# A change to a kernel

A Trainium2 kernel in raw Bass. Each change is traced through the code before it is run; then its result is given, and at the end why.

## The inputs

From the reference program:

~~~python
kernel_name = 'mk_decoder_postln_d2_seqx_r8_714a7e'
~~~

The reference program's inputs, by name, type and shape:

~~~text
x: float32 [8, 128, 256]
ctx_2048: float32 [8, 128, 256]
fside_S2_0: float32 [128]
L0_attn_w_qkv: float32 [256, 6144]
L0_attn_w_o: float32 [2048, 256]
L0_xattn_ssm_kernel: float32 [16, 256]
L0_xattn_D: float32 [16]
L0_ffn_gate: float32 [256, 32]
L0_ffn_gate_up_proj: float32 [32, 256, 192]
L0_ffn_down_proj: float32 [32, 96, 256]
L1_attn_wq: float32 [256, 256]
L1_attn_wk: float32 [64, 256]
L1_attn_wv: float32 [64, 256]
L1_attn_wo: float32 [256, 256]
L1_xattn_k: float32 [16, 256]
L1_ffn_Wg: float32 [704, 256]
L1_ffn_Wu: float32 [704, 256]
L1_ffn_Wd: float32 [256, 704]
L1_ffn_Wr: float32 [8, 256]
L1_ffn_Ag: float32 [8, 16, 256]
L1_ffn_Bg: float32 [8, 704, 16]
L1_ffn_Au: float32 [8, 16, 256]
L1_ffn_Bu: float32 [8, 704, 16]
L1_ffn_Ad: float32 [8, 16, 704]
L1_ffn_Bd: float32 [8, 256, 16]
~~~

## The kernel

This version passes the check below. Parts that the changes do not touch are left out, as marked.

~~~python
from contextlib import ExitStack
import concourse.bass as bass
from concourse import mybir
F32 = mybir.dt.float32
F32R = mybir.dt.float32r
BF16 = mybir.dt.bfloat16
U32 = mybir.dt.uint32
ALU = mybir.AluOpType
ACT = mybir.ActivationFunctionType
AX = mybir.AxisListType.X
P = 128
B, S, D = 8, 128, 256
DK = D // P
TOK = B * S
HALF = TOK // 2
# ... lines 16 to 20 left out
NQ, NKV, HD = 32, 8, 8
# ... lines 22 to 39 left out
Q_W, Q_WS, K_W, K_WS, V_W, O_W = 0, D, 2 * D, 3 * D, 4 * D, 4 * D + NKV * HD
Q_COLS = O_W + D
C_ID, C_COS, C_SIN, C_CAUSAL, C_HQ = 0, P, 2 * P, 3 * P, 4 * P
# ... lines 43 to 83 left out
def decoder_layers(nc, x_nat, x_t, ctx_t, w_attn0, wo_attn0, toep0, skip0, w_res, w_moe, w_down0, sel3, w_attn1, toep1, bias1,
                   w_ffn1, w_low, sel_low, w_bd, consts, out):
    with ExitStack() as ctx:
        def sb(name, shape, dt=F32):
            return ctx.enter_context(nc.sbuf_tensor(name, shape, dt))
        def sem(name):
            return ctx.enter_context(nc.semaphore(name))
        bank = ctx.enter_context(nc.psum_tensor("bank", [P, 8, 512], F32))
        xN = sb("xN", [P, B, D])
        rN = sb("rN", [P, B, D])
        xT = sb("xT", [P, DK, TOK])
# ... lines 95 to 98 left out
        agh = sb("agh", [P, DK, 2 * P], F32R)
        agl = sb("agl", [P, DK, 2 * P], F32R)
        bd = sb("bd", [P, D])
        ring = sb("ring", [P, 2, A_WO])
        outring = sb("outring", [P, 2, D])
        ringh = sb("ringh", [P, 2, A_WO], F32R)
        ringl = sb("ringl", [P, 2, A_WO], F32R)
# ... lines 106 to 111 stand in the diff
        ident = cst[:, C_ID:C_ID + P]
        lowraw = sb("lowraw", [P, 2, LOW])
        SF = sb("SF", [P, 2, 512])
        HB = sb("HB", [P, 2, 512])
        m1 = sb("m1", [P, B])
        r1 = sb("r1", [P, B])
# ... lines 118 to 127 left out
        hbase = [[xT[:, f // 2, (f % 2) * 512:(f % 2 + 1) * 512] for f in range(4)], [HB[:, f, :] for f in range(2)]]
        hbase[0] += [rN[:, 2 * f:2 * f + 2, :].rearrange("p a d -> p (a d)") for f in range(2)]
        hbase[1] += [lowraw[:, 0, f * 512:(f + 1) * 512] for f in range(4)]
        with ExitStack() as last_stage:
# ... lines 132 to 145 left out
            wrep = [rN[:, B // 2:B, :].rearrange("p n (c r) -> p (n c) r", r=RANK), wrep1[:]]
        with ExitStack() as first_stages:
            def sb_first(name, shape, dt=F32R):
                return first_stages.enter_context(nc.sbuf_tensor(name, shape, dt))
            sb_first("arena_start", [P, SHARED - 4 * HALF], F32)
            HTh = sb_first("HTh", [P, 2, HALF])
            HTl = sb_first("HTl", [P, 2, HALF])
# ... lines 153 to 158 left out
        cT = sb("cT", [P, DK, B, S])
        wq1 = sb("wq1", [P, DK, Q_COLS])
# ... lines 161 to 221 left out
        x_in = sem("x_in")
        xt_in = [sem("xt_in0"), sem("xt_in1")]
        first_in = [sem("first_q"), sem("first_k")]
        const_in = sem("const_in")
# ... lines 226 to 256 left out
        out0_banks = sem("out0_banks")
        sum_done = sem("sum_done")
        ln_var = sem("ln_var")
        ln_sd = sem("ln_sd")
        ln_scale = sem("ln_scale")
        ln_x0 = sem("ln_x0")
# ... lines 263 to 265 left out
        xt_act = sem("xt_act")
# ... lines 267 to 317 left out
        wo_done = sem("wo_done")
        wo_added = sem("wo_added")
# ... lines 320 to 352 left out
        dve_chain = sem("dve_chain")
# ... lines 354 to 367 left out
        def _(sp):
            def load_x(j):
                half = slice(j * HALF, (j + 1) * HALF)
                sp.dma_start(xT[:, :, half], x_t[:, half].rearrange("(k p) t -> p k t", p=P)).then_inc(xt_in[j], 16)
# ... lines 372 to 388 left out
            sp.dma_start(cst[:], consts).then_inc(const_in, 16)
            sp.dma_start(dskip[:], skip0.partition_broadcast(P)).then_inc(skip0_in, 16)
            sp.dma_start(xN[:], x_nat).then_inc(x_in, 16)
            sp.dma_start(cT[:], ctx_t.rearrange("(k p) b s -> p k b s", p=P)).then_inc(ctx_in, 16)
            sp.dma_start(wres[:], w_res).then_inc(wres_in, 16)
            sp.dma_start(wq1[:], w_attn1).then_inc(wq1_in, 16)
# ... lines 395 to 414 left out
            def load_factors(n):
                if n >= 3:
                    sp.wait_ge(h_done, 2 * n - 4)
                for e in range(n * P // INTER, (n * P + P - 1) // INTER + 1):
                    first, end = max(0, e * INTER - n * P), min(P, (e + 1) * INTER - n * P)
# ... lines 420 to 459 left out
            sp.wait_ge(ln_x0, 24)
            sp.dma_start(out[:, B // 2:B, :], xN[:, B // 2:B, :]).then_inc(out_done, 16)
            for first, end, _ in LAST_UNITS:
                sp.wait_ge(ln_x1, 20 + end)
                sp.dma_start(out[:, first:end, :], xN[:, first:end, :]).then_inc(out_done, 16)
            sp.wait_ge(out_done, 16 * (1 + len(LAST_UNITS)))
        @block.gpsimd
        def _(pool):
# ... lines 468 to 475 left out
            for part in range(3):
                pool.wait_ge(hi_first, part + 1)
                cols = slice(part * D, (part + 1) * D)
# ... lines 479 to 495 left out
            def conv_products(layer, h, slot, left, right):
                pool.wait_ge(conv_done, count(2 * (CH * layer + h - 1)))
                for m in range(DK):
                    a = left[:, m, :, bass.ds(CI * h, CI)].unsqueeze(2).broadcast_to([P, B, CI, CI])
                    c = right[:, m, :, bass.ds(CI * h, CI)].unsqueeze(3).broadcast_to([P, B, CI, CI])
                    o = pairs[layer][:, slot, m, :].rearrange("p (b j i) -> p b j i", b=B, j=CI)
                    pool.tensor_tensor(o, a, c, ALU.mult).then_inc(kv_done, 1)
            xTv = xT[:].rearrange("p k (b s) -> p k b s", b=B)
            def conv_fix(h, slot):
                pool.wait_ge(toep_in[slot], 4 * (h - slot) + 16)
                pool.wait_ge(diag_done, h + 1)
                pool.tensor_tensor(toep[:, slot, 0:P], toep[:, slot, 0:P], diag[:, slot, :], ALU.add)\
# ... lines 508 to 513 left out
            for h in range(CH):
                if h == 2:
                    pool.wait_ge(xt_act, 4)
# ... lines 517 to 521 left out
            split_moe(1, 1)
            pool.wait_ge(wq1_in, 16)
            keys = [wq1[:, k, K_W:V_W].rearrange("p (g q d) -> p g q d", q=REP, d=HD)[:, :, 0, :] for k in range(DK)]
            def compact(w):
                return w[:, K_W:K_W + P].rearrange("p (g d) -> p g d", d=HD)
            for k in range(DK):
                pool.tensor_copy(wqh[k][:, 0:2 * D], wq1[:, k, 0:2 * D])
# ... lines 529 to 534 stand in the diff
            pool.tensor_copy(identb[:], ident).then_inc(const_conv, 1)
            def routed(k):
                n, j = DOWN_ORDER[k] // 2, DOWN_ORDER[k] % 2
                pool.wait_ge(route_in[n % 3], 32 * (n // 3 + 1))
                pool.wait_ge(gu_done, DOWN_ORDER[k] + 1)
                if k >= 2:
                    pool.wait_ge(hl_done, k - 1)
                pool.tensor_tensor(HT[:, k % 2, :], H1[:, DOWN_ORDER[k] % LAG, :], factors[:, n % 3, j * HALF:(j + 1) * HALF],
                                   ALU.mult).then_inc(h_done, 1)
# ... lines 544 to 574 left out
            hq = cst[:, C_HQ:C_HQ + REP].unsqueeze(2).broadcast_to([P, REP, S])
            def rotate(g):
                r, j = g % 2, g // 2
                pool.wait_ge(rope_done, tabled("q", j, r, 1))
                b = slice(4 * j, 4 * j + 4)
                pool.tensor_tensor(TC[:, 0, r, b, :], TC[:, 0, r, b, :], TS[:, 0, r, b, :], ALU.add)\
                    .then_inc(rot_done, 1)
            def spread(b, r):
# ... lines 583 to 586 left out
                pool.tensor_tensor(ke[:, n % 4, :, :], TC[:, 1, r, b, :].unsqueeze(1).broadcast_to([P, REP, S]), hq,
                                   ALU.mult).then_inc(ke_done, 1)
            for r in range(2):
                ins = pool.tensor_tensor(choose[r].rearrange("p (m q d) -> p m q d", m=4, d=HD),
                                   ident[:, 32 * r:32 * r + 32].rearrange("p (m d) -> p m d", m=4).unsqueeze(2)
# ... lines 592 to 619 left out
            pool.wait_ge(xt_act, 16)
# ... lines 621 to 623 left out
            def scaled_products(m, j):
                batches = slice(j * B // 2, (j + 1) * B // 2)
                return pool.tensor_tensor(bx1v[:, m, batches, :], bx1[:, m, batches, :], xTv[:, m, batches, :], ALU.mult)
            def skip_products(m, j):
                sk = skr[:, m, j * CH * B // 2:(j + 1) * CH * B // 2].unsqueeze(2).broadcast_to([P, CH * B // 2, CI])
                batches = slice(j * B // 2, (j + 1) * B // 2)
# ... lines 630 to 663 left out
            for m in range(TOP1):
                pool.wait_ge(mask_evac, m + 1)
                for c in range(2 - m):
                    half = slice(c * HALF, (c + 1) * HALF)
                    for w in range(2):
                        pool.wait_ge(a_lo, 2 * c + w + 1)
                        pool.tensor_tensor(am[:, w, m, 1, half], ahl[:, w, 1, half].bitcast(F32), maskT[:, m, half],
                                           ALU.mult).then_inc(am_lo, 1)
            split_ffn1(2, 0)
            for q in range(TOP1):
                pool.wait_ge(picked, q + 1)
                pool.tensor_copy(wrep[q], (hit1, rest1)[q][:].rearrange("p b e -> p (b e)").unsqueeze(2)
                                 .broadcast_to([P, B * NE1, RANK])).then_inc(wrep_done, 1)
# ... lines 677 to 679 left out
        def _(act):
            for part, arrived in enumerate((first_in[0], first_in[1], ring_in[0])):
                act.wait_ge(arrived, 16)
                cols = slice(part * D, (part + 1) * D)
                act.activation(ringh[:, 0, cols], ring[:, 0, cols], ACT.Copy).then_inc(hi_first, 1)
            def evac_q(h, slot, j):
                first = isinstance(h, int) and h == 0
                act.wait_ge(proj_done, FIRST.index(j) + 1 if first else 6 * h + 1 + j)
# ... lines 688 to 690 left out
            def evac_v(h, slot, j):
                first = isinstance(h, int) and h == 0
                act.wait_ge(proj_done, FIRST.index(4 + j) + 1 if first else 6 * h + 5 + j)
                act.wait_ge(vc_done, count(2 * (h - 1)))
                act.activation(VT[:, slot, j * HALF:(j + 1) * HALF], bank[:, FIRST_BANKS[4 + j] if first else j, :], ACT.Copy)\
                    .then_inc(act_evac, 1)
            def exps(h, j):
                act.wait_ge(nmax_done, 2 * h + j + 1)
                act.wait_ge(el_done, count(2 * (h - 1) + j + 1))
                for b in range(4 * j, 4 * j + 4):
                    ins = act.activation(E[:, b * S:(b + 1) * S], bank[:, 2 + j, (b % 4) * S:(b % 4 + 1) * S], ACT.Exp,
                                         bias=nmax[:, b:b + 1], scale=DH ** -0.5, accum_out=rowsum[:, b:b + 1])
                ins.then_inc(exp_done, 1)
            def high_e(h, j):
                act.wait_ge(en_done, 2 * h + j + 1)
                act.wait_ge(csum_done, count(2 * (h - 1) + j + 1))
                half = slice(j * HALF, (j + 1) * HALF)
                act.activation(Eh[:, half], E[:, half], ACT.Copy).then_inc(eh_done, 1)
            def high_v(h, j):
                act.wait_ge(vc_done, 2 * h + j + 1)
                act.wait_ge(out0_done, h)
                half = slice(j * HALF, (j + 1) * HALF)
                act.activation(VTch[:, half], VTc[:, half], ACT.Copy).then_inc(vh_done, 1)
            def high_out(n, slot, used, at):
                act.wait_ge(outring_in[slot], 8 * (n - slot) + 16)
                act.wait_ge(used, at)
                act.activation(outh[:, slot, :], outring[:, slot, :], ACT.Copy).then_inc(wo_hi, 1)
# ... lines 718 to 740 left out
            act.wait_ge(const_in, 16)
            for h in range(4):
                act.activation(diag[:, h, :], ident, ACT.Identity, scale=dskip[:, h:h + 1]).then_inc(diag_done, 1)
            two_at_a_time(act, NH, head)
            def evac_keys(j, r):
                act.wait_ge(qkv_psum, made("s", j, r))
# ... lines 747 to 753 stand in the diff
                    act.activation(sd[:, half], mv[:, half, 1], ACT.Sqrt, bias=eps[:, 0:1]).then_inc(ln_sd, 1)
                deviations(lead)
                act.wait_ge(ln_scale, layer_norm + 1)
                for i in range(B // 2):
                    b = lead * B // 2 + i
                    x = bank[:, 4 + b // 2, (b % 2) * D:(b % 2 + 1) * D] if summed else rN[:, b, :]
                    act.activation(xN[:, b, :], x, ACT.Identity, bias=shift[:, i:i + 1],
                                   scale=rstd[:, b:b + 1]).then_inc(ln_x0, 1)
                deviations(1 - lead)
                if not turn:
                    return
                for n, (k, j) in enumerate(((0, 0), (1, 0), (0, 1), (1, 1))):
                    if n == 2 and layer_norm == 2:
# ... lines 767 to 774 stand in the diff
            def skip_diagonal(h):
# ... lines 776 to 782 stand in the diff
            def silu(i):
                act.wait_ge(g_done, i + 1)
                if i >= 2:
                    act.wait_ge(gu_done, i - 1)
                act.activation(SG[:, i % 2, :], bank[:, 3 * (i % 2), :], ACT.Silu).then_inc(silu_done, 1)
            def evac_router():
                act.wait_ge(rwt_psum, 1)
                act.activation(rwT[:, HALF:TOK], bank[0:NE0, 7, :], ACT.Copy).then_inc(rwt_done, 1)
            def high_half(i):
# ... lines 792 to 794 left out
                act.activation(HTh[:, i % 2, :], HT[:, i % 2, :], ACT.Copy).then_inc(hh_done, 1)
            def high_down(n):
                if n < 2:
                    high_out(NH + n, n % 2, out0_banks, 4)
# ... lines 799 to 802 left out
            act.activation(logitT, bank[:, 6, 0:2 * S], ACT.Copy).then_inc(lt_evac, 1)
# ... lines 804 to 817 left out
            norm_and_turn(2, high=True)
            def evac_pt(t):
# ... lines 820 to 822 left out
                act.activation(PT[t % 8], bank[:, 6 + t % 2, :], ACT.Copy).then_inc(turned_out, 1)
            def evac_y(n):
# ... lines 825 to 827 left out
                act.activation(SF[:, n % 2, :], bank[:, value_bank(n), :], ACT.Copy).then_inc(y_evac, 1)
            def evac_pair(q):
                act.wait_ge(y_psum, q + 1)
                if q >= 2:
                    act.wait_ge(wo_done, q - 1)
                act.activation(yT[q % 2].rearrange("p k b t -> p (k b t)"), bank[:, 5 + q // 3, :], ACT.Copy).then_inc(yt_evac, 1)
# ... lines 834 to 851 left out
            act.activation(sd[:, 0:B // 2], mv[:, 0:B // 2, 1], ACT.Sqrt, bias=eps[:, 0:1]).then_inc(ln_sd, 1)
            evac_pair(3)
            act.wait_ge(ln_scale, 4)
            for b in range(B // 2):
                act.activation(xN[:, b, :], rN[:, b, :], ACT.Identity, bias=shift[:, b:b + 1],
                               scale=rstd[:, b:b + 1]).then_inc(ln_x0, 1)
            act.wait_ge(ln_var, 8)
            act.activation(sd[:, B // 2:B], mv[:, B // 2:B, 1], ACT.Sqrt, bias=eps[:, 0:1]).then_inc(ln_sd, 1)
            for n, (k, j) in enumerate(((0, 0), (1, 0), (0, 1), (1, 1))):
                act.wait_ge(xt_psum, 12 + n + 1)
                act.activation(xT[:, k, j * HALF:(j + 1) * HALF], bank[:, 2 * k + j, :], ACT.Copy).then_inc(xt_act, 1)
# ... lines 863 to 873 left out
            def high_hidden(j):
# ... lines 875 to 877 left out
                act.activation(HSh[:, j % 4, :], HS[:, j % 4, :], ACT.Copy).then_inc(h_hi, 1)
            act.wait_ge(l1_psum, 1)
            act.activation(HS[:, 3, 0:2 * S], bank[:, 4, 2 * S:4 * S], ACT.Copy).then_inc(l1_evac, 1)
# ... lines 881 to 884 left out
            for m in range(TOP1):
                act.wait_ge(mask_psum, 2 * m + 2)
                act.activation(maskT[:, m, :], bank[:, 6 + m, :].bitcast(BF16), ACT.Copy).then_inc(mask_evac, 1)
# ... lines 888 to 894 left out
            for n in range(4):
                c, q = 1 - n // 2, n % 2
                act.wait_ge(wt_psum, n + 1)
                act.activation(WT[:, q, c * HALF:(c + 1) * HALF], bank[:, q, :], ACT.Copy).then_inc(wt_evac, 1)
            def last_deviations(n, first, end):
                act.wait_ge(ln_var, 11 + n)
                act.activation(sd[:, first:end], mv[:, first:end, 1], ACT.Sqrt, bias=eps[:, 0:1]).then_inc(ln_sd, 1)
            last_deviations(0, B // 2, B)
            act.wait_ge(ln_scale, 6)
            for b in range(B // 2, B):
                act.activation(xN[:, b, :], rN[:, b, :], ACT.Identity, bias=shift[:, b - B // 2:b - B // 2 + 1],
                               scale=rstd[:, b:b + 1]).then_inc(ln_x0, 1)
# ... lines 907 to 909 left out
        def _(dve):
            chained = [0]
            def link(ins):
                chained[0] += 1
                ins.then_inc(dve_chain, 1)
                dve.wait_ge(dve_chain, chained[0])
            for j in range(2):
                half = slice(j * HALF, (j + 1) * HALF)
                dve.wait_ge(xt_in[j], 16)
                for k in range(DK):
                    dve.tensor_copy(xTh[:, k, half], xT[:, k, half]).then_inc(x_high, 1)
# ... lines 921 to 925 left out
            dve.memset(eps[:], EPS).then_inc(eps_set, 1)
            dve.wait_ge(vn_ones, 1)
            dve.tensor_copy(ones[:], Vn[:, 0:P]).then_inc(ones_done, 1)
            def evac_k(h, slot, j):
                first = isinstance(h, int) and h == 0
                dve.wait_ge(proj_done, FIRST.index(2 + j) + 1 if first else 6 * h + 3 + j)
                dve.wait_ge(s_done, count(2 * (h - 1)))
                dve.tensor_copy(KT[:, slot, j * HALF:(j + 1) * HALF], bank[:, FIRST_BANKS[2 + j] if first else j, :]).then_inc(dve_evac, 1)
            def row_max(h, j):
# ... lines 935 to 938 left out
                dve.tensor_scalar(nmax[:, 4 * j:4 * j + 4], mx[:, 4 * j:4 * j + 4], -(DH ** -0.5), None, ALU.mult)\
                    .then_inc(nmax_done, 1)
            def recip(h, j):
                dve.wait_ge(exp_done, 2 * h + j + 1)
                dve.reciprocal(rinv[:, 4 * j:4 * j + 4], rowsum[:, 4 * j:4 * j + 4]).then_inc(rinv_done, 1)
                dve.wait_ge(rinv_done, 2 * h + j + 1)
                e = E[:, j * HALF:(j + 1) * HALF].rearrange("p (b k) -> p b k", b=4)
                dve.tensor_tensor(e, e, rinv[:, 4 * j:4 * j + 4].unsqueeze(2).broadcast_to([P, 4, S]), ALU.mult)\
                    .then_inc(en_done, 1)
            def low_e(h, j):
                dve.wait_ge(eh_done, 2 * h + j + 1)
                half = slice(j * HALF, (j + 1) * HALF)
                dve.tensor_tensor(El[:, half], E[:, half], Eh[:, half].bitcast(F32), ALU.subtract)\
                    .then_inc(el_done, 1)
            def low_v(h, j):
                dve.wait_ge(vh_done, 2 * h + j + 1)
                half = slice(j * HALF, (j + 1) * HALF)
                dve.tensor_tensor(VTcl[:, half], VTc[:, half], VTch[:, half].bitcast(F32), ALU.subtract)\
# ... lines 957 to 961 left out
            def scale_v(h, slot, j):
# ... lines 963 to 965 left out
                dve.tensor_tensor(VTc[:, j * HALF:(j + 1) * HALF], bank[:, 2 + j, :],
                                  VT[:, slot, j * HALF:(j + 1) * HALF], ALU.mult).then_inc(vc_done, 1)
# ... lines 968 to 983 left out
                    evac_k(h + 1, 1 - slot, 1)
                low_v(h, 0)
                scale_v(h, slot, 1)
                low_v(h, 1)
            evac_k(0, 0, 0)
            evac_k(0, 0, 1)
# ... lines 990 to 1019 stand in the diff
                                             bank[:, first_bank + q, :].rearrange("p (b d) -> p b d", b=2),
                                             xN[:, 2 * q:2 * q + 2, :], ALU.add)
                def statistics(j):
                    for b in range(4 * j, 4 * j + 4):
                        ins = dve.bn_stats(st[:, b, :], rN[:, b, :])
                    link(ins)
                    for b in range(4 * j, 4 * j + 4):
                        ins = dve.bn_aggr(mv[:, b, :], st[:, b, :])
                    ins.then_inc(ln_var, 1)
                def deviation_inverse(j):
                    half = slice(4 * j, 4 * j + 4)
                    dve.wait_ge(ln_sd, 2 * layer_norm + (j != lead) + 1)
                    link(dve.reciprocal(rstd[:, half], sd[:, half]))
                add(2 * lead)
                link(add(2 * lead + 1))
                statistics(lead)
                if not apart:
                    add(2 - 2 * lead)
                    link(add(3 - 2 * lead))
                deviation_inverse(lead)
                dve.scalar_tensor_tensor(shift[:], mv[:, 4 * lead:4 * lead + 4, 0], -1.0, rstd[:, 4 * lead:4 * lead + 4],
                                         ALU.mult, ALU.mult).then_inc(ln_scale, 1)
                if apart:
                    add(2 - 2 * lead)
                    link(add(3 - 2 * lead))
                statistics(1 - lead)
                deviation_inverse(1 - lead)
                for b in range(4 - 4 * lead, B - 4 * lead):
                    dve.scalar_tensor_tensor(xN[:, b, :], rN[:, b, :], mv[:, b, 0:1], rstd[:, b:b + 1].broadcast_to([P, D]),
                                             ALU.subtract, ALU.mult).then_inc(ln_x1, 1)
            def split_x(n_split, j):
                for k in range(DK):
                    dve.wait_ge(xt_high, 4 * n_split + 2 * j + k + 1)
# ... lines 1053 to 1059 stand in the diff
                    dve.wait_ge(conv_done, s + 1)
                    dve.wait_ge(osum_done, count(s - 1))
                    g = gate[:, l, :, bass.ds(CI * h, CI)].unsqueeze(2).broadcast_to([P, B, CI, CI])
                    dve.tensor_tensor(prod[:, l, :].rearrange("p (b j i) -> p b j i", b=B, j=CI),
                                      bank[:, 2 * slot + l, :].rearrange("p (b j i) -> p b j i", b=B, j=CI),
                                      g, ALU.mult).then_inc(prod_done, 1)
                for l in range(DK):
                    s = 2 * (CH * layer + h) + l
                    dve.wait_ge(prod_done, s + 1)
                    dve.tensor_reduce(oT[:, l, :, bass.ds(CI * h, CI)],
                                      prod[:, l, :].rearrange("p (b j i) -> p b j i", b=B, j=CI), AX, ALU.add)\
                        .then_inc(osum_done, 1)
            xTv = xT[:].rearrange("p k (b s) -> p k b s", b=B)
            dve.wait_ge(xt_act, 4)
# ... lines 1074 to 1076 left out
            norm_summed(1, ot_psum, [1, 2, 3, 4])
            for j in range(2):
                split_x(0, j)
            def chosen(values, n, top, mask, scratch, between=None):
                for b in range(B):
                    ins = dve.max(top8[:, b, :], values[:, b, :])
                link(ins)
# ... lines 1084 to 1087 left out
                link(ins)
                link(dve.tensor_copy(idxf[:], idx8[:]))
                iota = cst[:, C_IOTA:C_IOTA + n].unsqueeze(1).broadcast_to([P, B, n])
                for r in range(top):
# ... lines 1092 to 1095 left out
                    at = idxf[:, :, r:r + 1].broadcast_to([P, B, n])
                    link(dve.tensor_tensor(scratch if r else mask, iota, at, ALU.is_equal))
                    if r:
                        link(dve.tensor_tensor(mask, mask, scratch, ALU.add))
            dve.wait_ge(logit_done, 1)
            lg = bank[:, 4, 0:B * NE0].rearrange("p (b e) -> p b e", b=B)
            link(dve.tensor_reduce(m1[:], lg, AX, ALU.max))
            dve.tensor_tensor(e0, lg, m1[:].unsqueeze(2).broadcast_to([P, B, NE0]), ALU.subtract)\
                .then_inc(logits_shifted, 1)
            def gated(i):
# ... lines 1106 to 1109 left out
                dve.tensor_tensor(H1[:, i % LAG, :], bank[:, 1 + i % 2, :], SG[:, i % 2, :], ALU.mult).then_inc(gu_done, 1)
# ... lines 1111 to 1122 left out
            dve.tensor_tensor(rw, rw, r1[:].unsqueeze(2).broadcast_to([P, B, NE0]), ALU.mult).then_inc(rw_done, 1)
            gated(4)
            dve.wait_ge(rwt_psum, 1)
            dve.tensor_copy(rwT[:, 0:HALF], bank[0:NE0, 5, :]).then_inc(rwt_done, 1)
# ... lines 1127 to 1142 left out
            def turn_queries(j, r, t):
                dst, table = ((TC, cos), (TS, sin))[t]
                dve.wait_ge(qkv_psum, made("q", j, r, t))
                dve.tensor_tensor(dst[:, 0, r, 4 * j:4 * j + 4, :],
                                  bank[:, PRODUCT_BANKS[made("q", j, r, t) - 1], :].rearrange("p (b t) -> p b t", b=4),
                                  table, ALU.mult).then_inc(rope_done, 1)
            def turn_keys(j):
# ... lines 1150 to 1152 left out
                dve.tensor_tensor(k_turned, bank[:, PRODUCT_BANKS[made("k", j) - 1], :].rearrange("p (b t) -> p b t", b=4),
                                  k_table.unsqueeze(1).broadcast_to([P, 4, S]), ALU.mult).then_inc(rope_done, 1)
            dve.wait_ge(const_conv, 2)
            dve.tensor_copy(k_table[0:P // 2], cst[0:P // 2, C_COS:C_COS + P])
            link(dve.tensor_copy(k_table[P // 2:P], cst[P // 2:P, C_SIN:C_SIN + P]))
# ... lines 1158 to 1160 left out
            def norm_y(n):
# ... lines 1162 to 1165 left out
                dve.reciprocal(yr[:], y[:, :, :, HD]).then_inc(y_rec, 1)
                dve.wait_ge(y_rec, n + 1)
                to = yN[:, n // 2, n % 2 * P:(n % 2 + 1) * P].rearrange("p (m q d) -> p q m d", q=REP, d=HD)
                dve.tensor_tensor(to, y[:, :, :, 0:HD], yr[:].unsqueeze(3).broadcast_to([P, REP, NKV // 2, HD]), ALU.mult)\
                    .then_inc(yn_done, 1)
            causal = cst[:, C_CAUSAL:C_CAUSAL + P].unsqueeze(1).broadcast_to([P, REP, S])
            def add_pair(q):
                dve.wait_ge(wo_done, q + 1)
                dve.tensor_tensor(rN[:, 2 * q:2 * q + 2, :], bank[:, 5 + 2 * (q // 3), :].rearrange("p (b d) -> p b d", b=2),
                                  xN[:, 2 * q:2 * q + 2, :], ALU.add).then_inc(wo_added, 1)
            def scores_of(t):
                return probs[t % 12].rearrange("p (q s) -> p q s", q=REP)
            for n in range(2 * B):
                for t in range(4 * n, 4 * n + 4):
# ... lines 1180 to 1184 left out
                    dve.tensor_tensor(scores_of(t), bank[:, t % 4, :].rearrange("p (q s) -> p q s", q=REP), causal, ALU.add)\
# ... lines 1186 to 1197 left out
                for t in range(4 * n, 4 * n + 4):
                    dve.wait_ge(masked1, t + 1)
                    dve.tensor_reduce(mx1[:, t % 12, :], scores_of(t), AX, ALU.max).then_inc(max1_done, 1)
                if n >= 3:
                    norm_y(n - 3)
                if 3 <= n < 7:
# ... lines 1204 to 1209 stand in the diff
                return ins
            def aggregate(first, end):
                for b in range(first, end):
                    ins = dve.bn_aggr(mv[:, b, :], st[:, b, :])
                ins.then_inc(ln_var, 1)
            def inverse_root(first, end, at):
                dve.wait_ge(ln_sd, at)
                link(dve.reciprocal(rstd[:, first:end], sd[:, first:end]))
            dve.wait_ge(y_psum, 3)
            dve.wait_ge(wo_done, 1)
            dve.tensor_copy(yT[0].rearrange("p k b t -> p (k b t)"), bank[:, 5, :]).then_inc(yt_evac, 1)
            dve.wait_ge(wo_added, 2)
            link(statistics_of(0, B // 2))
            aggregate(0, B // 2)
            norm_y(2 * B - 3)
            norm_y(2 * B - 2)
            norm_y(2 * B - 1)
            inverse_root(0, B // 2, 7)
            dve.wait_ge(ln_x0, 12)
            dve.scalar_tensor_tensor(shift[:], mv[:, 0:B // 2, 0], -1.0, rstd[:, 0:B // 2], ALU.mult, ALU.mult).then_inc(ln_scale, 1)
# ... lines 1230 to 1242 stand in the diff
                conv_reduce(1, h, slot, cT)
            conv1(0, 0)
            conv1(1, 1)
            with dve.Fori(1, CH // 4) as i:
                conv1(2 * i, 0)
                conv1(2 * i + 1, 1)
            dve.wait_ge(bx1v_done, 1)
            for m in range(DK):
                ins = dve.tensor_reduce(skr[:, m, :], bx1v[:, m, :, :].rearrange("p b (h i) -> p (b h) i", i=CI),
                                        AX, ALU.add)
# ... lines 1253 to 1258 left out
            for m in range(DK):
                dve.tensor_tensor(oT[:, m, :, CI * (CH - 2):S], oT[:, m, :, CI * (CH - 2):S],
                                  bx1[:, m, :, CI * (CH - 2):S], ALU.add).then_inc(sum_done, 1)
            norm_summed(4, ot_psum, [5, 6, 7, 8])
            for j in range(2):
                split_x(2, j)
            def low_input(n):
                c, w = n // 2, n % 2
                dve.wait_ge(a_hi, n + 1)
                half = slice(c * HALF, (c + 1) * HALF)
                dve.scalar_tensor_tensor(ahl[:, w, 1, half], bank[:, A_BANKS[n], :], SCALING,
                                         ahl[:, w, 0, half].bitcast(F32), ALU.mult, ALU.subtract).then_inc(a_lo, 1)
            dve.wait_ge(l1_done, 1)
            lg1 = bank[:, 4, 0:B * NE0].rearrange("p (b e) -> p b e", b=B)[:, :, 0:NE1]
            link(dve.tensor_reduce(m1[:], lg1, AX, ALU.max))
            dve.tensor_tensor(we1[:], lg1, m1[:].unsqueeze(2).broadcast_to([P, B, NE1]), ALU.subtract)\
# ... lines 1275 to 1278 left out
            link(ins)
            for b in range(B):
                ins = dve.max_index(idx8[:, b, :], top8[:, b, :], we1[:, b, :])
            link(ins)
            link(dve.tensor_copy(idxf[:], idx8[:]))
            iota1 = cst[:, C_IOTA:C_IOTA + NE1].unsqueeze(1).broadcast_to([P, B, NE1])
            def expert_is(q):
                return idxf[:, :, q:q + 1].broadcast_to([P, B, NE1])
            for q in range(TOP1):
                ins = dve.tensor_tensor(pick[:, q, :, :], iota1, expert_is(q), ALU.is_equal)
            link(ins)
            dve.tensor_copy(maskrep[:, 0, :, :, :], pick[:, 0, :, :].unsqueeze(3).broadcast_to([P, B, NE1, RANK]))\
                .then_inc(mrep_done, 1)
            link(dve.tensor_tensor(pick[:, 1, :, :], pick[:, 1, :, :], pick[:, 0, :, :], ALU.subtract))
            dve.tensor_copy(maskrep[:, 1, :, :, :], pick[:, 1, :, :].unsqueeze(3).broadcast_to([P, B, NE1, RANK]))\
# ... lines 1294 to 1296 left out
            def hidden(k):
# ... lines 1298 to 1307 left out
                dve.tensor_tensor(h, bank[:, UP[c], :], SF[:, c, :], ALU.mult).then_inc(f_mul, 1)
# ... lines 1309 to 1312 left out
            def masked_high(m, c):
                dve.wait_ge(mask_psum, 2 * m + 1)
                half = slice(c * HALF, (c + 1) * HALF)
                for w in range(2):
                    dve.tensor_tensor(am[:, w, m, 0, half], ahl[:, w, 0, half].bitcast(F32),
                                      bank[:, 4 + m, :].bitcast(BF16)[:, half], ALU.mult).then_inc(am_hi, 1)
# ... lines 1319 to 1323 left out
            for w in range(2):
                dve.tensor_tensor(am[:, w, 1, 1, HALF:TOK], ahl[:, w, 1, HALF:TOK].bitcast(F32),
                                  bank[:, 5, :].bitcast(BF16)[:, HALF:TOK], ALU.mult).then_inc(am_last, 1)
# ... lines 1327 to 1345 left out
            for c in (1, 0):
                dve.wait_ge(wt_evac, 4 - 2 * c)
                half = slice(c * HALF, (c + 1) * HALF)
# ... lines 1349 to 1351 left out
                dve.tensor_tensor(HS[:, 2 * c, :], HS[:, 2 * c, :], HS[:, 2 * c + 1, :], ALU.add).then_inc(dw_done, 1)
# ... lines 1353 to 1360 left out
            dve.wait_ge(ln_x0, 20)
# ... lines 1362 to 1367 left out
            dve.wait_ge(ln_sd, 11)
            link(dve.reciprocal(rstd[:, B // 2:B], sd[:, B // 2:B]))
            dve.scalar_tensor_tensor(shift[:], mv[:, B // 2:B, 0], -1.0, rstd[:, B // 2:B], ALU.mult, ALU.mult)\
                .then_inc(ln_scale, 1)
            for n, (first, end, at) in enumerate(LAST_UNITS):
# ... lines 1373 to 1377 left out
                dve.wait_ge(ln_sd, 12 + n)
                link(dve.reciprocal(rstd[:, first:end], sd[:, first:end]))
                for b in range(first, end):
                    dve.scalar_tensor_tensor(xN[:, b, :], last_sum[b], mv[:, b, 0:1], rstd[:, b:b + 1].broadcast_to([P, D]),
                                             ALU.subtract, ALU.mult).then_inc(ln_x1, 1)
        @block.tensor
        def _(pe):
# ... lines 1385 to 1411 left out
            def key_weights(h, j):
                pe.wait_ge(el_done, 2 * h + j + 1)
                half = slice(j * HALF, (j + 1) * HALF)
                pe.matmul(bank[:, 2 + j, :], ones[:], Eh[:, half], start=True, stop=False)
                pe.matmul(bank[:, 2 + j, :], ones[:], El[:, half], start=False, stop=True).then_inc(csum_done, 1)
# ... lines 1417 to 1420 left out
            def attn_out(h, slot):
                pe.wait_ge(wo_split, h + 1)
                for b in range(B):
# ... lines 1424 to 1430 left out
                    if isinstance(h, int) and h == NH - 1 and b % 2 == 1:
                        ins.then_inc(out0_banks, 1)
# ... lines 1433 to 1469 left out
            def project_first(c):
# ... lines 1471 to 1473 left out
                for k in range(DK):
                    pe.wait_ge(x_high, 2 * j + k + 1)
                    wc = slice(part * D + k * P, part * D + (k + 1) * P)
# ... lines 1477 to 1481 left out
                for k in range(DK):
                    wc = slice(part * D + k * P, part * D + (k + 1) * P)
                    pe.matmul(o, ringl[:, 0, wc], xTh[:, k, halves[j]], start=False, stop=False)
                for k in range(DK):
                    pe.wait_ge(x_low, 2 * j + k + 1)
                    wc = slice(part * D + k * P, part * D + (k + 1) * P)
                    ins = pe.matmul(o, ringh[:, 0, wc], xTl[:, k, halves[j]], start=False, stop=(k == DK - 1))
                ins.then_inc(proj_done, 1)
            for c in FIRST:
# ... lines 1491 to 1508 stand in the diff
                        if j == 0:
                            pe.wait_ge(done, steps[l])
                        for b in range(4 * j, 4 * j + 4):
                            ins = pe.matmul(bank[:, 4 + b // 2, (b % 2) * D + l * P:(b % 2) * D + (l + 1) * P],
                                            oT[:, l, b, :], ident, start=False, stop=(b % 2 == 1 and l == DK - 1),
                                            skip_group_check=True)
                            if b % 2 == 1 and l == DK - 1:
                                ins.then_inc(ot_psum, 1)
            def begin_with_x(q):
                pe.matmul(bank[:, 4 + q, :], ident, xN[:, 2 * q:2 * q + 2, :].rearrange("p b d -> p (b d)"),
                          start=True, stop=False, skip_group_check=True)
# ... lines 1520 to 1525 left out
            pe.wait_ge(xt_act, 4)
# ... lines 1527 to 1532 left out
            turn(1)
            pe.wait_ge(wres_in, 16)
            def logits():
                pe.wait_ge(xt_act, 8)
                for k in range(DK):
                    for g in range(4):
                        ins = pe.matmul(bank[32 * g:32 * (g + 1), 6, 0:2 * S], wres[:, k, R_GATE:R_GATE + NE0],
                                        xT[:, k, 2 * g * S:2 * (g + 1) * S], start=(k == 0), stop=(k == DK - 1))
                ins.then_inc(lt_psum, 1)
            def turn_logits():
                pe.wait_ge(lt_evac, 1)
                to = bank[:, 4, 0:B * NE0].rearrange("p (g i e) -> p i g e", g=4, i=2)
                for i in range(2):
                    ins = pe.transpose(to[:, i, :, :], logitT[:, i * S:(i + 1) * S], ident)
                ins.then_inc(logit_done, 1)
            def turn_router():
                pe.wait_ge(rw_done, 1)
                for b in range(B):
                    ins = pe.transpose(bank[0:NE0, 5 + 2 * (b // 4), (b % 4) * S:(b % 4 + 1) * S], rw[:, b, :], ident)
# ... lines 1552 to 1653 left out
            turn(2, range(B // 2, B))
            pe.wait_ge(xt_act, 12)
# ... lines 1656 to 1658 left out
            def turn_probs(t):
# ... lines 1660 to 1666 left out
                for q in range(REP):
                    ins = pe.transpose(bank[:, 6 + t % 2, q * S:(q + 1) * S], probs[t % 12][:, q * S:(q + 1) * S], ident)
# ... lines 1669 to 1682 left out
            def turn_y(n):
# ... lines 1684 to 1688 left out
                for q in range(REP):
                    ins = pe.transpose(bank[:, turned_bank(n), q * S:(q + 1) * S], SF[:, n % 2, q * S:(q + 1) * S], ident)
                ins.then_inc(y_turned, 1)
            def turn_pair(q):
# ... lines 1693 to 1695 left out
                if 1 <= q < 3:
                    pe.wait_ge(wo_added, q)
                for k in range(DK):
                    for b in (2 * q, 2 * q + 1):
                        at = (2 * k + b % 2) * S
                        ins = pe.transpose(bank[:, 5 + q // 3, at:at + S], yN[:, b, k * P:(k + 1) * P], ident)
                ins.then_inc(y_psum, 1)
            def project_out(b):
                q = b // 2
# ... lines 1705 to 1711 stand in the diff
            project_queries(0, 1, 0)
            project_queries(0, 1, 1)
            values(0, B // 2)
            scores1(1)
            values(B // 2, B)
            for n in range(1, 2 * B):
# ... lines 1718 to 1742 left out
            turn_y(last - 2)
            turn_probs(4 * last + 1)
            turn_probs(4 * last + 2)
            turn_probs(4 * last + 3)
            weigh(last - 1)
            weigh(last)
            turn_y(last - 1)
# ... lines 1750 to 1755 stand in the diff
            begin_with_x(0)
            begin_with_x(1)
            pe.wait_ge(xt_act, 16)
            conv_layer(1)
            begin_with_x(2)
            begin_with_x(3)
            pe.wait_ge(skip_add, 2)
            turn_back(sum_done, (1, 2))
            turn(4)
            def logits1(j):
                pe.wait_ge(xt_act, 18 + 2 * j)
                for k in range(DK):
                    for g in range(4):
                        ins = pe.matmul(bank[32 * g:32 * (g + 1), 4, (2 + j) * S:(3 + j) * S], wres[:, k, R_WR:R_WR + NE0],
                                        xT[:, k, (4 * j + g) * S:(4 * j + g + 1) * S], start=(j == 0 and k == 0),
                                        stop=(k == DK - 1), skip_group_check=True)
                return ins
            def turn_logits1():
                pe.wait_ge(l1_evac, 1)
                for j in range(2):
                    ins = pe.transpose(bank[:, 4, j * S:(j + 1) * S], HS[:, 3, j * S:(j + 1) * S], ident)
                ins.then_inc(l1_done, 1)
            def rank_inputs(n):
                c, w = n // 2, n % 2
                o, cols = bank[:, A_BANKS[n], :], slice(w * P, (w + 1) * P)
# ... lines 1781 to 1788 left out
            def turn_masks(m):
                pe.wait_ge(mrep_done, m + 1)
                for at in (4 + m, 6 + m):
# ... lines 1792 to 1796 left out
                    for b in range(B):
                        ins = pe.transpose(to[:, b * S:(b + 1) * S], maskrep[:, m, b, :, :].rearrange("p e r -> p (e r)"),
                                           identb[:])
                    ins.then_inc(mask_psum, 1)
            def with_ranks(o, f, w, m, c):
                half = halves[c]
# ... lines 1803 to 1805 left out
                pe.matmul(o, blh[:, f, w, :], am[:, w, m, 0, half], start=False, stop=False, skip_group_check=True)
                pe.matmul(o, bll[:, f, w, :], am[:, w, m, 0, half], start=False, stop=False, skip_group_check=True)
# ... lines 1808 to 1837 left out
            def down_ranks(j):
# ... lines 1839 to 1844 left out
                pe.matmul(o, ringh[:, f % 2, cols], HSl[:, j % 4, :], start=False, stop=(f == FB - 1),
                          skip_group_check=True).then_inc(f_adp, 1)
# ... lines 1847 to 1982 left out
~~~

## The check

Each version is built for the chip and then run in the instruction-level simulator with its race detector on. The run must end, and the outputs must be finite and agree with the reference within bounds. A version can fail by a data race, a semaphore race, a deadlock, NaN or inf, wrong values, a read of memory that it has not written, or a refusal by the build. The simulator fills memory that was never written with NaN and refuses most reads of bytes that still belong to an earlier tile. The race detector takes semaphore waits and drains, with what follows from them, as order. Queue order serves between TensorE's matmuls and transposes, except in the row-tile case below; on another engine it does not order a compute instruction's write after an earlier compute instruction's read, whatever the distance. It also counts as data races, when nothing orders them, two engines on one PSUM bank and 32-partition quadrant, reads included; two matmuls from different row tiles of one tiling mode into one bank and quadrant; and two Pool instructions in which different Q7 cores both read or both write the same 16 partitions, the cores being counted from each operand's start partition. A wait on an engine's compute instruction covers its earlier compute instructions. Most reads of SBUF or PSUM bytes last written under another tensor's name are refused, padding included.

## Change 1, to the kernel above

~~~diff
--- before.py
+++ after.py
@@ -106,6 +106,7 @@
         st = sb("st", [P, B, 6])
         mv = sb("mv", [P, B, 2])
         eps = sb("eps", [P, 1])
+        root = sb("root", [P, 1])
         sd = sb("sd", [P, B])
         rstd = sb("rstd", [P, B])
         shift = sb("shift", [P, B // 2])
@@ -529,6 +530,7 @@
                 ins = pool.tensor_copy(compact(wqh[k]), keys[k])
             ins.then_inc(wq_hi, 1)
             pool.wait_ge(wq_hi, 1)
+            pool.wait_ge(ln_scale, 2)
             for k in range(DK):
                 pool.tensor_tensor(wql[k][:, 0:2 * D], wq1[:, k, 0:2 * D], wqh[k][:, 0:2 * D].bitcast(F32), ALU.subtract)
                 pool.tensor_tensor(compact(wql[k]), keys[k], compact(wqh[k]).bitcast(F32), ALU.subtract).then_inc(wq_split, 1)
@@ -747,7 +749,7 @@
                 act.activation(TC[:, 1, r, 4 * j:4 * j + 4, :],
                                bank[:, PRODUCT_BANKS[made("s", j, r) - 1], :].rearrange("p (b t) -> p b t", b=4), ACT.Copy)\
                     .then_inc(act_evac, 1)
-            def norm_and_turn(layer_norm, turn=True, high=False, lead=0, first_bank=0, summed=False):
+            def norm_and_turn(layer_norm, turn=True, high=False, lead=0, summed=False):
                 def deviations(j):
                     half = slice(j * B // 2, (j + 1) * B // 2)
                     act.wait_ge(ln_var, 2 * layer_norm + (j != lead) + 1)
@@ -767,8 +769,8 @@
                         evac_keys(0, 0)
                         evac_keys(0, 1)
                     act.wait_ge(xt_psum, 4 * layer_norm + n + 1)
-                    act.activation(xT[:, k, j * HALF:(j + 1) * HALF], bank[:, first_bank + 2 * k + j, :], ACT.Copy)\
-                        .then_inc(xt_act, 1)
+                    act.activation(xT[:, k, j * HALF:(j + 1) * HALF], bank[:, 6 - 2 * j + k if layer_norm == 0 else 2 * k + j, :],
+                                   ACT.Copy).then_inc(xt_act, 1)
                     if high:
                         act.activation(xTh[:, k, j * HALF:(j + 1) * HALF], bank[:, 2 * k + j, :], ACT.Copy)\
                             .then_inc(xt_high, 1)
@@ -776,7 +778,8 @@
                 act.wait_ge(toep_fix, h - 3)
                 act.activation(diag[:, h % 4, :], ident, ACT.Identity, scale=dskip[:, h:h + 1]).then_inc(diag_done, 1)
             act.wait_ge(eps_set, 1)
-            norm_and_turn(0, first_bank=4)
+            act.activation(root[:], eps[:], ACT.Sqrt)
+            norm_and_turn(0, summed=True)
             for h in range(4, CH):
                 skip_diagonal(h)
             norm_and_turn(1, high=True, summed=True)
@@ -990,30 +993,49 @@
             two_at_a_time(dve, NH, head)
             def summed(b):
                 return bank[:, 4 + b // 2, (b % 2) * D:(b % 2 + 1) * D]
-            def norm_summed(layer_norm, produced, steps):
-                dve.wait_ge(ln_x0, 4 * layer_norm)
-                for j in range(2):
-                    half = slice(4 * j, 4 * j + 4)
-                    dve.wait_ge(produced, steps[2 * j + 1])
-                    for b in range(4 * j, 4 * j + 4):
-                        ins = dve.bn_stats(st[:, b, :], summed(b))
-                    link(ins)
+            def norm_summed(layer_norm, produced, steps, half_summed=False):
+                def add(q):
+                    dve.wait_ge(produced, steps[q])
+                    return dve.tensor_tensor(rN[:, 2 * q:2 * q + 2, :],
+                                             bank[:, 4 + q, :].rearrange("p (b d) -> p b d", b=2),
+                                             xN[:, 2 * q:2 * q + 2, :], ALU.add)
+                def sums(b):
+                    return rN[:, b, :] if half_summed and b >= 4 else summed(b)
+                def statistics(first, end):
+                    for b in range(first, end):
+                        ins = dve.bn_stats(st[:, b, :], sums(b))
+                    return ins
+                def aggregate_half(j):
                     for b in range(4 * j, 4 * j + 4):
                         ins = dve.bn_aggr(mv[:, b, :], st[:, b, :])
                     ins.then_inc(ln_var, 1)
-                    dve.wait_ge(ln_sd, 2 * layer_norm + j + 1)
-                    link(dve.reciprocal(rstd[:, half], sd[:, half]))
-                    if j == 0:
-                        dve.scalar_tensor_tensor(shift[:], mv[:, half, 0], -1.0, rstd[:, half], ALU.mult, ALU.mult)\
-                            .then_inc(ln_scale, 1)
+                if layer_norm == 0:
+                    dve.wait_ge(x_in, 16)
+                else:
+                    dve.wait_ge(ln_x0, 4 * layer_norm)
+                dve.wait_ge(produced, steps[1])
+                link(statistics(0, 4))
+                aggregate_half(0)
+                if half_summed:
+                    add(2)
+                else:
+                    dve.wait_ge(produced, steps[3])
+                    statistics(4, 5)
+                dve.wait_ge(ln_sd, 2 * layer_norm + 1)
+                link(dve.reciprocal(rstd[:, 0:4], sd[:, 0:4]))
+                dve.scalar_tensor_tensor(shift[:], mv[:, 0:4, 0], -1.0, rstd[:, 0:4], ALU.mult, ALU.mult)\
+                    .then_inc(ln_scale, 1)
+                if half_summed:
+                    link(add(3))
+                link(statistics(4 if half_summed else 5, B))
+                aggregate_half(1)
+                dve.wait_ge(ln_sd, 2 * layer_norm + 2)
+                link(dve.reciprocal(rstd[:, 4:B], sd[:, 4:B]))
                 for b in range(4, B):
-                    dve.scalar_tensor_tensor(xN[:, b, :], summed(b), mv[:, b, 0:1], rstd[:, b:b + 1].broadcast_to([P, D]),
+                    dve.scalar_tensor_tensor(xN[:, b, :], sums(b), mv[:, b, 0:1], rstd[:, b:b + 1].broadcast_to([P, D]),
                                              ALU.subtract, ALU.mult).then_inc(ln_x1, 1)
             def norm(layer_norm, produced, steps, first_bank=4, lead=0, apart=False):
-                if layer_norm == 0:
-                    dve.wait_ge(x_in, 16)
-                if layer_norm > 0:
-                    dve.wait_ge(ln_x0, 4 * layer_norm)
+                dve.wait_ge(ln_x0, 4 * layer_norm)
                 def add(q):
                     dve.wait_ge(produced, steps[q])
                     return dve.tensor_tensor(rN[:, 2 * q:2 * q + 2, :],
@@ -1053,7 +1075,7 @@
                     half = slice(j * HALF, (j + 1) * HALF)
                     dve.tensor_tensor(xTl[:, k, half], xT[:, k, half], xTh[:, k, half].bitcast(F32), ALU.subtract)\
                         .then_inc(xt_hl, 1)
-            norm(0, out0_banks, [1, 2, 3, 4])
+            norm_summed(0, out0_banks, [1, 2, 3, 4], half_summed=True)
             def conv_reduce(layer, h, slot, gate):
                 for l in range(DK):
                     s = 2 * (CH * layer + h) + l
@@ -1204,6 +1226,8 @@
                     turn_queries(1, (n - 3) // 2, (n - 3) % 2)
                 if n in (10, 14):
                     add_pair((n - 10) // 4)
+            def last_pair(b):
+                return bank[:, 7, (b % 2) * D:(b % 2 + 1) * D]
             def statistics_of(first, end):
                 for b in range(first, end):
                     ins = dve.bn_stats(st[:, b, :], rN[:, b, :])
@@ -1230,13 +1254,15 @@
             add_pair(2)
             dve.wait_ge(wo_added, 3)
             statistics_of(B // 2, B - 2)
-            add_pair(3)
-            dve.wait_ge(wo_added, 4)
-            link(statistics_of(B - 2, B))
+            dve.wait_ge(wo_done, 4)
+            for b in range(B - 2, B):
+                ins = dve.bn_stats(st[:, b, :], last_pair(b))
+            link(ins)
             aggregate(B // 2, B)
             inverse_root(B // 2, B, 8)
             for b in range(B // 2, B):
-                dve.scalar_tensor_tensor(xN[:, b, :], rN[:, b, :], mv[:, b, 0:1], rstd[:, b:b + 1].broadcast_to([P, D]),
+                x = rN[:, b, :] if b < B - 2 else last_pair(b)
+                dve.scalar_tensor_tensor(xN[:, b, :], x, mv[:, b, 0:1], rstd[:, b:b + 1].broadcast_to([P, D]),
                                          ALU.subtract, ALU.mult).then_inc(ln_x1, 1)
             dve.wait_ge(xt_act, 16)
             def conv1(h, slot):
@@ -1491,18 +1517,28 @@
                 project_first(c)
             pe.wait_ge(ones_done, 1)
             two_at_a_time(pe, NH, head)
+            def add_x(q):
+                pe.matmul(bank[:, 4 + q, :], ident, xN[:, 2 * q:2 * q + 2, :].rearrange("p b d -> p (b d)"),
+                          start=False, stop=False, skip_group_check=True)
+            pe.wait_ge(const_in, 16)
+            pe.wait_ge(x_in, 16)
+            add_x(0)
+            add_x(1)
             attn_out(NH - 1, 1)
             conv(0, 1, 1)
-            def turn(layer_norm, batches=range(B), first_bank=0):
+            def turned_place(layer_norm, k, j):
+                if layer_norm == 0:
+                    return bank[:, 6 - 2 * j + k, :]
+                return bank[:, 2 * k + j, :]
+            def turn(layer_norm, batches=range(B)):
                 for b in batches:
                     pe.wait_ge(ln_x1 if b >= 4 else ln_x0, 4 * layer_norm + b % 4 + 1)
                     for k in range(DK):
-                        ins = pe.transpose(bank[:, first_bank + 2 * k + b // 4, (b % 4) * S:(b % 4 + 1) * S],
+                        ins = pe.transpose(turned_place(layer_norm, k, b // 4)[:, (b % 4) * S:(b % 4 + 1) * S],
                                            xN[:, b, k * P:(k + 1) * P], ident)
                         if b % 4 == 3:
                             ins.then_inc(xt_psum, 1)
-            pe.wait_ge(const_in, 16)
-            turn(0, first_bank=4)
+            turn(0)
             def turn_back(done, steps):
                 for j in range(2):
                     for l in range(DK):
@@ -1705,7 +1741,8 @@
                 pe.wait_ge(yt_evac, q + 1)
                 for k in range(DK):
                     ins = pe.matmul(bank[:, 5 + 2 * (q // 3), (b % 2) * D:(b % 2 + 1) * D], yT[q % 2][:, k, b % 2, :],
-                                    wq1[:, k, O_W:O_W + D], start=(k == 0), stop=(k == DK - 1))
+                                    wq1[:, k, O_W:O_W + D], start=(q < 3 and k == 0), stop=(k == DK - 1),
+                                    skip_group_check=True)
                 if b % 2 == 1:
                     ins.then_inc(wo_done, 1)
             scores1(0)
@@ -1750,6 +1787,8 @@
             turn_y(last)
             project_out(5)
             turn_pair(3)
+            pe.matmul(bank[:, 7, :], ident, xN[:, 6:8, :].rearrange("p b d -> p (b d)"), start=True, stop=False,
+                      skip_group_check=True)
             project_out(6)
             project_out(7)
             turn(3)
~~~

### Trace

1. Hunks in the diff's order.
 - SBUF: `root` [P, 1] F32 is added.
 - Pool: `pool.wait_ge(ln_scale, 2)` before the `wql` products.
 - ACT `norm_and_turn`: `first_bank` is dropped, and layer norm 0 evacuates bank `6 - 2 * j + k`.
 - ACT: a `Sqrt` of `eps` into `root`, and `norm_and_turn(0, summed=True)`.
 - DVE `norm_summed`: rewritten with `half_summed`, touching banks 4-7, `rN`, `xN`, `st`, `mv`, `ln_var`, `ln_scale`, `ln_x1`. `norm` loses its layer 0 case.
 - DVE: layer norm 0 becomes `norm_summed(0, out0_banks, [1, 2, 3, 4], half_summed=True)`.
 - DVE layer norm 3: `last_pair` reads bank 7; `add_pair(3)` is removed.
 - PE: `add_x(0)`, `add_x(1)` into banks 4 and 5; `turn(0)` writes the places 6, 7, 4, 5.
 - PE: `project_out` for q = 3 accumulates in bank 7 onto an identity product of `xN[:, 6:8]`.

2. `root`. `act.wait_ge(eps_set, 1)` precedes `act.activation(root[:], eps[:], ACT.Sqrt)`, and DVE's memset of `eps` carries that increment. Nothing printed reads `root`. Growth is 4 bytes a partition before padding, and both operands are SBUF operands of ACT. Closed.

3. Pool's wait. Layer norm 0 makes `ln_scale` 1 and layer norm 1 makes it 2, both on DVE. Could DVE need a later Pool instruction first? Pool's convolution loop for layer 0 and `split_moe(1, 1)` stand before the wait. What follows it, `wq_split`, `const_conv` and `routed`, is met on DVE only after layer norm 1 (`dve.wait_ge(const_conv, 2)` comes after the gating). Some consumers are left out, but no printed line closes a cycle.

4. `add_x`. PE waits `const_in` 16 and `x_in` 16, so `ident` and `xN` have landed. The products are fp32 of shape [P, 512], one bank each, with `start=False`. Banks 4 and 5 hold attention sums that earlier heads opened, whose start flags stand in left-out lines. The accumulation rests on the bits those heads set, as the Trainium skill's PSUM page states for matmuls without the clearing flag. `attn_out(NH - 1, 1)` follows on the same queue and increments `out0_banks` at b = 1, 3, 5, 7. DVE's `dve.wait_ge(produced, steps[1])` is 2, so banks 4 and 5 are complete with x included. Batches 4-7 get x through `add(2)` and `add(3)` instead. The sums are consistent.

5. Layer norm 0 on DVE, in issue order: wait `x_in` 16; wait `out0_banks` 2; `bn_stats` of batches 0-3 from banks 4 and 5, linked; `bn_aggr`, `ln_var` 1; `add(2)`, which waits `out0_banks` 3 and reads bank 6; wait `ln_sd` 1; reciprocal, linked; `shift` with `ln_scale` 1; then `link(add(3))`, which waits `out0_banks` 4 and reads bank 7; then statistics of batches 4-7 from `rN`. So the read of bank 7 is issued after the increment of `ln_scale`.

6. ACT in layer norm 0. `deviations(0)` gives `ln_sd` 1, then `act.wait_ge(ln_scale, layer_norm + 1)` is 1. For i = 0, b = 0 the source is bank 4 columns 0-255, and `ln_x0` becomes 1. Batches 2 and 3 read bank 5. `deviations(1 - lead)`, the ACT step that waits for `ln_var` 2, comes only after all four. So no `ln_x0` increment waits on anything DVE does after `shift`.

7. PE's `turn(0)`. First trip, b = 0: `pe.wait_ge(ln_x0, 1)`. For k = 0, j = 0 the place is bank 6; for k = 1 it is bank 6 - 0 + 1 = 7, columns 0-127. Does anything order this transpose into bank 7 after DVE's `add(3)` read of bank 7? The chain behind `ln_x0` 1 is ACT's b = 0 activation, ACT's wait for `ln_scale` 1, and DVE's `shift` instruction. A wait on an engine's compute instruction covers its earlier compute instructions, so `add(2)` and bank 6 are covered. `add(3)` is later than `shift` in the queue, so it is not.

8. Another order for bank 7? `link(add(3))` increments `dve_chain`, and only DVE's own wait is printed for it. The next signal behind `add(3)` is `ln_var` 2, which ACT meets after its `ln_x0` loop. PE first meets a consequence of `add(3)` at b = 4, `pe.wait_ge(ln_x1 ...)`, after batches 0-3 have all written bank 7. Between `attn_out` and `turn(0)` stands `conv(0, 1, 1)`, whose body is left out. It belongs to the layer 0 convolution, whose `conv_reduce` DVE starts only after `norm_summed(0)`, and no printed line links it to `add(3)`. The old code issued `add(2)` and `add(3)` before `ln_scale` because `apart` was False, which is what made banks 4-7 free by `ln_x0` 1.

9. What the overlap means. `add(3)` reads all 512 columns of bank 7 on 128 partitions, and the transposes for b = 0 to 3, k = 1 write the same bank and quadrants. The Trainium skill's PSUM page says that a TensorE write and a VectorE access to one bank and quadrant at the same time is a collision error and is not arbitrated. If the transpose landed first, `add(3)` would also add transposed x in place of the attention sum. The finding is an unordered write after read and bank conflict.

10. The other half of the new placement. Batches 4-7 go to banks 4 and 5 (j = 1, k = 0 and 1). ACT's reads of banks 4 and 5 end with `ln_x0` 4, which PE waited for at b = 3, and DVE's `bn_stats` there precede `ln_scale`. ACT's evacuation order (0,0), (1,0), (0,1), (1,1) gives banks 6, 7, 4, 5, which matches `xt_psum` 1 to 4. That half closes.

11. Layer norms 1 and 4. `dve.wait_ge(produced, steps[3])` now precedes `ln_scale`. For layer norm 1, `turn_back` makes both halves before the following `turn`, so PE does not need `ln_scale` for them. `statistics(4, 5)` and `link(statistics(5, B))` cover batches 4-7 once, and the transposes go to banks 0-3, away from the sums. Closed.

12. Layer norm 3. `turn_pair(3)` uses bank 6, while the identity product and `project_out(6)` and `(7)` use bank 7, since 5 + 2 * (3 // 3) = 7. The identity product has `start=True`, and both column halves then accumulate. `wo_done` 4 follows b = 7, and DVE waits for it before `last_pair`. `wo_added` stops at 3, and the printed PE wait needs at most 2. Whether bank 7's last evacuation is ordered before the identity product depends on left-out lines. The later `begin_with_x(3)` comes after `xt_act` 16, which implies `ln_x1` was reached.

13. Weighing. The layer norm 0 conflict on bank 7 comes first in the run and holds on every schedule, because no printed wait lies between `add(3)` and the transposes for b = 0 to 3. Nothing earlier looks like a deadlock, a build refusal or an unwritten read. The forecast is a data race between DVE's `add(3)` and PE's `turn(0)` in bank 7.

Verdict before the run: it fails with a data race (chance of passing: 6 in 100).

### Result

The version failed with a data race.

~~~text
PsumBankConflict: PSUM bank conflict (core 0): PE WRITE(bank) and the earlier DVE READ(bank) both use PSUM bank 7, partitions 0-31, and nothing orders them: the earlier instruction is DVE instruction #295 and engine PE is only synchronized with DVE instructions through #294.
Prior Instruction I-2985 : DVE TensorTensor wait:S[out0_banks]>=4 out=[dt.float32@rN_set+1536:[[2048, 128], [1, 512]]] in=[dt.float32@bank_set+3584:[[4096, 128], [1, 512]], dt.float32@xN_set+1536:[[2048, 128], [1, 512]]] op=AluOpType.add  update:S[dve_chain]++1
Current Instruction I-5238 :  PE Matmult out=[dt.float32@bank_set+3584:[[4096, 128], [1, 128]]] in=[dt.float32@cst_set:[[552, 128], [1, 128]], dt.float32@xN_set+128:[[2048, 128], [1, 128]]] start_tensor_calc=True stop_tensor_calc=True is_transpose=True tile_size=(128, 128) tile_position=(0, 0) 
~~~

## Trying a fix

Steps 5 to 9 found this fault: DVE instruction #295, which waits for `out0_banks` 4, is `add(3)` reading bank 7, and PE is synchronized only through #294, `shift`. PE's I-5238 is batch 0's k = 1 transpose. A repair must put `add(3)` before `ln_scale` increments; the bank placement stays.

~~~diff
--- before.py
+++ after.py
@@ -1019,4 +1019,5 @@
                 if half_summed:
                     add(2)
+                    add(3)
                 else:
                     dve.wait_ge(produced, steps[3])
@@ -1026,6 +1027,4 @@
                 dve.scalar_tensor_tensor(shift[:], mv[:, 0:4, 0], -1.0, rstd[:, 0:4], ALU.mult, ALU.mult)\
                     .then_inc(ln_scale, 1)
-                if half_summed:
-                    link(add(3))
                 link(statistics(4 if half_summed else 5, B))
                 aggregate_half(1)
~~~

Both adds now precede `shift`, so `ln_scale` 1 and the `ln_x0` it releases cover the reads of banks 6 and 7. The linked reciprocal covers both writes of `rN` before the statistics. `out0_banks` 4 comes from `attn_out`, ahead of `turn(0)`, so no cycle arises. The main risk is a fault the first one hid, in the accumulation of `add_x` or in layer norm 3's bank 7, where some waits are left out. Passing is likely. Chance of passing: 85 in 100.

The patched version passed the check.

The run confirms the reordered version in the simulator; it was not run on a chip. The patch cures the fault. It gives up the overlap of `add(3)` with ACT's first normalizations and keeps the new banks. "A repair must put `add(3)` before `ln_scale` increments" is too strong: a PE wait for `ln_var` 2 before the transposes would also order the pair, though it was not tried. The other hunks were not tested alone.

## Why change 1 failed

The deciding rule is the check's: a wait on an engine's compute instruction covers its earlier compute instructions, and none behind it. The old code was protected because `apart` was False, so both adds were issued before `ln_scale`.

The Trainium skill's PSUM page says a TensorE write and a VectorE read of one bank and quadrant are not arbitrated: they raise `PSUM_COLLISION` and the read mostly returns wrong data. On a chip the result would be at risk wherever the two overlap (not run).

The trace in hindsight. The forecast of the trace was right, by the right cause. Step 7 decided it. Step 8 correctly excluded other printed orders, with `ln_x1` first met at b = 4; its reading of `conv(0, 1, 1)` rested on a left-out body, and the message confirms that nothing there orders the pair.

The deciding steps 5 to 8 hold.

Steps 3, 4 and 12 left doubts on unseen lines: a Pool cycle, the start flags in banks 4 and 5, and bank 7's earlier evacuation. The failing run stops before settling these; the patched version keeps those lines, and its pass settles them for the simulator. Step 12 named no second fault.

To carry over. When a result's PSUM place moves, or an instruction reading that bank moves past a semaphore increment, trace the writer's wait back to the incrementing compute instruction and check that every earlier reader of the bank on that engine is issued at or before it, or is ordered before the writer by another wait or an explicit drain.
